# A change to a kernel

A Trainium2 kernel in raw Bass. Each change is traced through the code before it is run; then its result is given, and at the end why.

## The inputs

From the reference program:

~~~python
kernel_name = 'mk_prb_d1_jaxref_r8_8ea115'
_drawn_inputs = setup_inputs
def setup_inputs(seed: int=0):
    np.random.seed(seed)
    _w = jnp.asarray
    def _L0_attn_setup():
        import jax, jax.numpy as jnp
        import numpy as np
        N_EMBD = 128
        N_HEAD = 16
        HEAD_DIM = N_EMBD // N_HEAD
        LATENT_DIM = N_EMBD // 2
        B, T = (4, 256)
        key = jax.random.key(seed)
        ks = jax.random.split(key, 5)
        def init(k, fan_in, fan_out):
            bound = 1.0 / np.sqrt(fan_in)
            return jax.random.uniform(k, (fan_in, fan_out), jnp.float32, -bound, bound)
        return {'x': jax.random.normal(ks[0], (B, T, N_EMBD), jnp.float32), 'Wc_down': init(ks[1], N_EMBD, LATENT_DIM), 'Wq_up': init(ks[2], LATENT_DIM, N_EMBD), 'Wkv_up': init(ks[3], LATENT_DIM, 2 * HEAD_DIM), 'Wc_proj': init(ks[4], N_EMBD, N_EMBD)}
    _L0_attn_in = _L0_attn_setup()
    def _L0_ffn_setup():
        import jax, jax.numpy as jnp
        import numpy as np
        B, S, D, F, E, NS, K = (2, 128, 128, 512, 8, 8, 2)
        FS = F // NS
        key = jax.random.key(seed)
        ks = jax.random.split(key, 8)
        scale = 0.02
        return {'hidden_states': jax.random.normal(ks[0], (B, S, D), jnp.float32), 'gate_W': jax.random.normal(ks[1], (E, D), jnp.float32) * scale, 'w1_e': jax.random.normal(ks[2], (E, D, F), jnp.float32) * scale, 'w3_e': jax.random.normal(ks[3], (E, D, F), jnp.float32) * scale, 'w2_e': jax.random.normal(ks[4], (E, F, D), jnp.float32) * scale, 'w1_s': jax.random.normal(ks[5], (NS, D, FS), jnp.float32) * scale, 'w3_s': jax.random.normal(ks[6], (NS, D, FS), jnp.float32) * scale, 'w2_s': jax.random.normal(ks[7], (NS, FS, D), jnp.float32) * scale}
    _L0_ffn_in = _L0_ffn_setup()
    _d = {'L0_attn_x': _L0_attn_in['x'], 'L0_attn_Wc_down': _L0_attn_in['Wc_down'], 'L0_attn_Wq_up': _L0_attn_in['Wq_up'], 'L0_attn_Wkv_up': _L0_attn_in['Wkv_up'], 'L0_attn_Wc_proj': _L0_attn_in['Wc_proj'], 'L0_ffn_gate_W': _L0_ffn_in['gate_W'], 'L0_ffn_w1_e': _L0_ffn_in['w1_e'], 'L0_ffn_w3_e': _L0_ffn_in['w3_e'], 'L0_ffn_w2_e': _L0_ffn_in['w2_e'], 'L0_ffn_w1_s': _L0_ffn_in['w1_s'], 'L0_ffn_w3_s': _L0_ffn_in['w3_s'], 'L0_ffn_w2_s': _L0_ffn_in['w2_s']}
    _x0 = _d['L0_attn_x']
    _d['L0_attn_x'] = jax.random.normal(jax.random.fold_in(jax.random.key(seed), 1), (8, 512, 128), dtype=_x0.dtype)
    del _x0
    return _d
def setup_inputs(seed=0):
    import zlib
    import numpy as np
    out = dict(_drawn_inputs(seed))
    spreads = {}
    factors = {'L0_attn_Wc_down': 2.803,
     'L0_attn_Wq_up': 8.0,
     'L0_attn_Wkv_up': 2.872,
     'L0_attn_Wc_proj': 2.883,
     'L0_ffn_gate_W': 8.0,
     'L0_ffn_w1_e': 8.0,
     'L0_ffn_w3_e': 8.0,
     'L0_ffn_w2_e': 8.0,
     'L0_ffn_w1_s': 8.0,
     'L0_ffn_w3_s': 8.0,
     'L0_ffn_w2_s': 8.0}
    for name, (base, spread) in spreads.items():
        noise = np.random.default_rng([zlib.crc32(name.encode()), seed]).standard_normal(out[name].shape)
        drawn = base * np.exp(spread * noise) if base else spread * noise
        out[name] = jnp.asarray(drawn.astype(out[name].dtype))
    for name, factor in factors.items():
        out[name] = (out[name] * factor).astype(out[name].dtype)
    return out
~~~

## The kernel

This version passes the check below. Parts that the changes do not touch are left out, as marked.

~~~python
from contextlib import ExitStack
import concourse.bass as bass
from concourse import mybir
F32 = mybir.dt.float32
BF16 = mybir.dt.bfloat16
U32 = mybir.dt.uint32
I32 = mybir.dt.int32
ALU = mybir.AluOpType
ACT = mybir.ActivationFunctionType
AX = mybir.AxisListType
P = 128
D = 128
LAT = 64
HEADS, HD = 16, 8
GROUPS = 4
HG = HEADS // GROUPS
TB = 4
T = TB * P
B = 8
NT = B * TB
N = NT * P
EXPERTS, TOPK = 8, 2
# ... lines 23 to 29 left out
TILES = N * TOPK // P + EXPERTS
# ... lines 31 to 35 left out
PARTS = 3
MROW = 96
STACKED = MROW + PARTS
PAYLOAD = 3 + PARTS
PCOL = {0: 0, 1: 512, 3: 896, 2: 1024}
PCOLS = 1280
A_BANKS = [(3, 0, 1), (3, 1, 1), (3, 2, 1), (3, 3, 1), (2, 0, 1), (2, 1, 1), (2, 2, 1), (2, 3, 1),
# ... lines 43 to 55 stand in the diff
    at = []
    def put(time, *item):
        at.append((time, len(at), item))
# ... lines 59 to 62 left out
    for g in range(GROUPS):
# ... lines 64 to 68 left out
        for i in range(NB):
            put(start + pace["b"] + pace["group"] * i / NB, "b", g, i)
        put(start + pace["pv"], "pv", g)
# ... lines 72 to 78 stand in the diff
                pace["first"] + (pace["end"] - pace["first"]) * (n - early) / (units - early))
    for n in range(units):
# ... lines 81 to 85 left out
        if n:
            put(due(n) + 0.75 * span, "fin", n - 1)
# ... lines 88 to 108 stand in the diff
    return 0 if isinstance(b, int) and b == 0 else each * b + (first - each)
def sequences(eng, run):
    run(0, FIRST)
    with eng.Fori(1, B - 1) as b:
        run(b, MID)
# ... lines 114 to 124 stand in the diff
        def bank(name, shape):
            return ctx.enter_context(nc.psum_tensor(name, shape, F32))
# ... lines 127 to 139 stand in the diff
        w13_now = sb("w13_now", [P, 2, 2, F])
        w2_now = sb("w2_now", [P, 2, FC, D])
        wdown = sb("wdown", [P, P])
        wq = sb("wq", [P, P])
# ... lines 144 to 146 left out
        gwT = sb("gwT", [P, EXPERTS])
        ident = sb("ident", [P, P])
        ident16 = sb("ident16", [P, P], BF16)
        never = sb("never", [P, P], BF16)
        earlier = sb("earlier", [P, P], BF16)
        ones16 = sb("ones16", [P, P], BF16)
        count_i = sb("count_i", [P, P], I32)
        count_f = sb("count_f", [P, P])
        lane_i = sb("lane_i", [P, 1], I32)
# ... lines 156 to 158 left out
        minus_half = sb("minus_half", [P, NT])
        zeros = sb("zeros", [P, P])
        x_all = sb("x_all", [P, NT, D])
        xnT = sb("xnT", [P, N])
        stats = sb("stats", [P, NT, 6])
        meanvar = sb("meanvar", [P, NT, 2])
        vareps = sb("vareps", [P, NT])
        rstd = sb("rstd", [P, NT])
# ... lines 167 to 175 left out
        row_i = sb("row_i", [P, TOPK, NT], I32)
        col_f = sb("col_f", [P, TOPK, NT])
# ... lines 178 to 186 stand in the diff
        experts = sb("experts", [1, TILES], I32)
        ids_now = sb("ids_now", [P, PER], U32)
        gates_now = sb("gates_now", [P, PER])
        latT = sb("latT", [P, T])
        qparts = sb("qparts", [P, PARTS, T], BF16)
        qleft = sb("qleft", [P, T])
        qst = sb("qst", [P, HEADS, T], BF16)
        kleft = sb("kleft", [P, TB, HD])
        krows = sb("krows", [P, TB, P], BF16)
        kst = sb("kst", [P, T], BF16)
        vaug = sb("vaug", [P, TB, 32])
# ... lines 198 to 200 left out
        mT = sb("mT", [PARTS * HG, T], BF16)
        probT = sb("probT", [P, 2, HG, PCOLS])
        hraw = sb("hraw", [P, T])
        dinv = sb("dinv", [P, TB * HG])
        y = sb("y", [P, TB, D])
        yT = sb("yT", [P, T])
# ... lines 207 to 209 left out
        ga = sb("ga", [P, F])
# ... lines 211 to 217 stand in the diff
        room = [spare[:, N + NE * i:N + NE * (i + 1)] for i in range(14)]
        (lshift, lexp, probs, same, first, probs2, second, weight, cumul, rank, thresh, restart, picked,
# ... lines 220 to 225 left out
        xn_dram = nc.dram_tensor("xn_scratch", (N + P, D), F32, kind="Internal").ap()
        r_dram = nc.dram_tensor("routed_scratch", (N + P, D), F32, kind="Internal").ap()
        s_w = [sem(f"weights_loaded_{e}") for e in range(1 + EXPERTS)]
        s_small = sem("small_weights_loaded")
        s_zero = sem("buffers_zeroed")
        s_const = sem("constants_made")
        s_gwT = sem("gate_weights_turned")
        s_gwTs = sem("gate_weights_saved")
        s_xl = [sem(f"x_loaded_{c}") for c in range(B)]
        s_vareps = sem("variance_ready")
        s_rstd = sem("rstd_ready")
# ... lines 237 to 241 left out
        s_lread = sem("logits_read")
# ... lines 243 to 245 left out
        s_spare = sem("routing_done_with_room")
# ... lines 247 to 252 stand in the diff
        s_table = sem("table_ready")
# ... lines 254 to 263 stand in the diff
        s_mparts = sem("maxima_parts_ready")
        s_mT = sem("maxima_turned")
        s_mst = sem("maxima_stored")
        s_m = [sem(f"maxima_loaded_{g}") for g in range(GROUPS)]
        s_b = sem("b_scored")
        s_exp = sem("b_exped")
        s_pv = sem("heads_summed")
# ... lines 271 to 278 stand in the diff
        s_g = sem("g_ready")
# ... lines 280 to 290 left out
        s_res = sem("result_ready")
        s_rl = [sem(f"routed_rows_loaded_{k}") for k in range(2)]
        s_merged = sem("merged")
# ... lines 294 to 301 stand in the diff
            return PER * b - PER
        def staged(b, j):
# ... lines 304 to 311 stand in the diff
            x_tiles = x.rearrange("b (t p) d -> b p t d", p=P)
            out_tiles = out.rearrange("b (t p) d -> b p t d", p=P)
            for c in range(B):
                sp.dma_start(x_all[:, TB * c:TB * c + TB, :], x_tiles[c]).then_inc(s_xl[c], 16)
            sp.dma_start(gw[:], gate_W).then_inc(s_small, 16)
            sp.wait_ge(s_zero, 1)
            sp.dma_start(wdown[:, 0:LAT], Wc_down).then_inc(s_small, 16)
            sp.dma_start(wq[0:LAT, :], Wq_up).then_inc(s_small, 16)
            sp.dma_start(wkv[0:LAT, :], Wkv_up).then_inc(s_small, 16)
            sp.dma_start(wproj[:], Wc_proj).then_inc(s_small, 16)
            for c in range(B):
                sp.wait_ge(s_norm, c + 1)
                rows = xn_dram[c * T:(c + 1) * T, :].rearrange("(t p) d -> p t d", p=P)
                sp.dma_start(rows, xn[:, TB * c:TB * c + TB, :]).then_inc(s_xnst, 16)
# ... lines 326 to 376 left out
            def sequence(b, kind):
# ... lines 378 to 383 left out
                if kind == LAST:
                    sp.wait_ge(s_scat, 16 * (1 + TILES))
                    for c in range(B + 2):
                        if c < B:
                            if c >= 2:
                                sp.wait_ge(s_merged, c - 1)
                            rows = r_dram[c * T:(c + 1) * T, :].rearrange("(t p) d -> p t d", p=P)
                            sp.dma_start(rbuf[:, c % 2, :].rearrange("p (t d) -> p t d", d=D), rows).then_inc(s_rl[c % 2], 16)
                        if 2 <= c < B + 1:
                            sp.wait_ge(s_merged, c - 1)
                            sp.dma_start(out_tiles[c - 2], x_all[:, TB * (c - 2):TB * (c - 1), :]).then_inc(s_out, 16)
                    sp.wait_ge(s_res, B)
                    sp.dma_start(out_tiles[B - 1], x_all[:, TB * (B - 1):TB * B, :]).then_inc(s_out, 16)
            sequences(sp, sequence)
            sp.wait_ge(s_out, 16 * B)
        @block.tensor
        def _(pe):
            def transposes(of, eye, where, done):
                for t in range(TB):
                    last = nc.tensor.transpose(where(t), of(t), eye)
# ... lines 404 to 436 stand in the diff
                        scores_b(b, kind, item)
# ... lines 438 to 458 stand in the diff
                    if n < FC:
                        nc.tensor.matmul(gb[:], w1[:, 0, n * P:(n + 1) * P], xnT[:, bass.ds(b * T, T)], start=True,
# ... lines 461 to 466 left out
                elif what == "u":
                    n = item[1]
                    pe_wait(s_h, units(b) + n)
# ... lines 470 to 480 left out
                elif what == "fin":
# ... lines 482 to 490 left out
                    else:
# ... lines 492 to 496 left out
                        for c in range(FC):
                            last = nc.tensor.matmul(slotb[:, 0:D], hid[:, n % 2, c * P:(c + 1) * P], w2_now[:, j % 2, c, :],
                                                    start=(c == 0), stop=(c == FC - 1))
                        last.then_inc(s_fin, 1)
# ... lines 501 to 505 left out
                elif what == "slot":
                    i = item[1]
                    if i == 0:
                        pe.wait_ge(s_spare, 1)
# ... lines 510 to 517 stand in the diff
                for c in range(FC):
                    last = nc.tensor.matmul(o[:, c * P:(c + 1) * P], w13_now[:, j % 2, which, c * P:(c + 1) * P],
                                            xsT[:, j % 2, :], start=(c == 0), stop=True, skip_group_check=True)
                last.then_inc(done, 1)
# ... lines 522 to 526 left out
            def pe_wait(s, n):
                if not (isinstance(n, int) and n == 0):
                    pe.wait_ge(s, n)
            def scores_a(b, kind, item):
                _, g, i = item
                t, h0, n = A_BANKS[i]
                if (g, i) == (0, 0):
# ... lines 534 to 540 stand in the diff
                diagonal = o[:, 0:n * keys].rearrange("p (h s) -> p h s", h=n)[:, :, t * P:keys]
                nc.tensor.matmul(diagonal, ident16[:], never[:].unsqueeze(1).broadcast_to([P, n, P]), start=False,
                                 stop=True, skip_group_check=True).then_inc(s_a, 1)
            def scores_b(b, kind, item):
                _, g, i = item
# ... lines 546 to 552 stand in the diff
                        w = T - s * P
# ... lines 554 to 559 left out
                else:
                    eye = ident16[:].unsqueeze(1).broadcast_to([P, 2, P])
# ... lines 562 to 586 stand in the diff
                pe.wait_ge(s_norm, c + 1)
# ... lines 588 to 591 left out
                if c == 0:
                    pe.wait_ge(s_gwTs, 1)
                else:
                    logits(c - 1)
            logits(B - 1)
# ... lines 597 to 602 stand in the diff
        @block.scalar
        def _(act):
# ... lines 605 to 607 left out
            for c in range(B):
# ... lines 609 to 618 stand in the diff
                    act.wait_ge(s_lread, 1)
# ... lines 620 to 636 stand in the diff
                    act.wait_ge(s_b, B_ALL * b + NB * g + i + 1)
                    if i == 0:
                        if kind == FIRST and g == 0:
                            act.wait_ge(s_place, 1)
                            act.wait_ge(s_xnst, 16 * (B + 1))
                        if kind != FIRST or g >= 2:
                            act.wait_ge(s_pv, GROUPS * b + max(g - 1, 0))
# ... lines 644 to 661 stand in the diff
                elif what == "g":
# ... lines 663 to 667 left out
                elif what == "xs":
# ... lines 669 to 671 left out
                    nc.scalar.copy(xsT[:, j % 2, :], slotb[:, 0:P]).then_inc(s_xsT, 1)
                elif what == "fin" and item[1] >= FC:
# ... lines 674 to 676 left out
                    nc.scalar.activation(ys[:, j % 3, :], slotb[:, 0:D], ACT.Copy, scale=gates_now[:, j:j + 1]).then_inc(s_ys, 1)
# ... lines 678 to 682 left out
        def _(dve):
            count = {"local": 0, "base": 0}
            def link(ins):
                count["local"] += 1
# ... lines 687 to 693 stand in the diff
                return ap.rearrange("p (e t) -> p e t", e=EXPERTS)
            def spread(ap, n):
                return ap.unsqueeze(2).broadcast_to([ap.shape[0], ap.shape[1], n])
            def tt(o, a, c, op):
# ... lines 698 to 704 stand in the diff
                link(nc.vector.tensor_scalar(by_token(weight), count_f[:, 0:EXPERTS].unsqueeze(1).broadcast_to([P, NT, EXPERTS]),
# ... lines 706 to 719 left out
                tt(by_expert(mask16).rearrange("p e t -> p t e"), by_token(first), by_token(second), ALU.add).then_inc(s_mask, 1)
            def place():
# ... lines 722 to 761 left out
                link(nc.vector.tensor_copy(experts[:], experts_f[:]))
# ... lines 763 to 783 stand in the diff
                link(nc.vector.scalar_tensor_tensor(out=col[:, 0], in0=col[:, 1], scalar=float(P), in1=col[:, 0],
# ... lines 785 to 790 left out
                dve.sem_inc(s_table, 1)
            def do(b, kind, item):
                what = item[0]
                if what == "choose":
# ... lines 795 to 802 stand in the diff
                    dve.wait_ge(s_scat, 16 * (tiles(b) + 1))
                    n = SHARE[kind]
                    nc.vector.tensor_copy(ids_now[:, 0:n], ids[:, bass.ds(tiles(b), n)])
# ... lines 806 to 822 stand in the diff
                    nc.vector.tensor_copy(krows[:, :, 48:72], krows[:, :, 0:24]).then_inc(s_krows, 1)
                elif what == "a":
                    _, g, i = item
                    t, h0, n = A_BANKS[i]
# ... lines 827 to 833 stand in the diff
                    m = nmax[:, :, HG * g:HG * g + HG]
                    dve.wait_ge(s_amax, A_ALL * b + NA * (g + 1))
                    if kind != FIRST or g:
                        dve.wait_ge(s_mT, GROUPS * b + g)
# ... lines 838 to 840 left out
                    tt(mparts[:, :, 2, :], mleft[:], mparts[:, :, 1, :], ALU.subtract).then_inc(s_mparts, 1)
                elif what == "maxima":
                    g = item[1]
# ... lines 844 to 861 stand in the diff
                    if kind != FIRST or n:
# ... lines 863 to 875 left out
                elif what == "merge":
                    c = item[1]
                    dve.wait_ge(s_rl[c % 2], 16 * (c // 2 + 1))
                    rows = x_all[:, TB * c:TB * c + TB, :].rearrange("p t d -> p (t d)")
                    tt(rows, rows, rbuf[:, c % 2, :], ALU.add).then_inc(s_merged, 1)
                elif what == "out":
                    filled(b, kind, item)
# ... lines 883 to 900 stand in the diff
                link(last)
                for t in range(TB * c, TB * c + TB):
                    last = nc.vector.bn_aggr(meanvar[:, t, :], stats[:, t, :])
# ... lines 904 to 917 stand in the diff
            link(nc.vector.tensor_scalar(pad_row[:], lane[:], float(PAD), None, ALU.add))
            link(nc.vector.tensor_scalar(pad_minus[:], pad_row[:], -1.0, None, ALU.mult))
            links["ahead"] = count["local"]
# ... lines 921 to 951 stand in the diff
            def gather(b, j):
                nc.gpsimd.indirect_dma_start(xs[:, j % 3, :], None, xn_dram,
# ... lines 954 to 963 stand in the diff
                    pool.wait_ge(s_ids, b)
                    pool.sem_inc(s_apart, 1)
                    for j in range(3):
                        gather(b, j)
                elif what == "xs":
                    j = item[1] - FC
                    if j + 3 < SHARE[kind]:
                        pool.wait_ge(s_xsT, tiles(b) + j + 1)
                        pool.sem_inc(s_apart, 1)
                        gather(b, j + 3)
                elif what == "fin" and item[1] >= FC:
                    j = item[1] - FC
                    pool.wait_ge(s_ys, tiles(b) + j + 2)
                    pool.sem_inc(s_apart, 1)
# ... lines 978 to 1004 left out
~~~

## The check

Each version is built for the chip and then run in the instruction-level simulator with its race detector on. The run must end, and the outputs must be finite and agree with the reference within bounds. A version can fail by a data race, a semaphore race, a deadlock, NaN or inf, wrong values, a read of memory that it has not written, or a refusal by the build. The simulator fills memory that was never written with NaN and refuses most reads of bytes that still belong to an earlier tile.

## Change 1, to the kernel above

~~~diff
--- before.py
+++ after.py
@@ -43,13 +43,14 @@
            (1, 0, 2), (1, 2, 2), (0, 0, 4)]
 B_BANKS = [(h, 1, (0,)) for h in range(HG)] + [(h, 1, (1, 3)) for h in range(HG)] + [(0, 2, (2,)), (2, 2, (2,))]
 NA, NB = len(A_BANKS), len(B_BANKS)
-RING = 2
+RING = 4
+DEEP = 3
 A_ALL, B_ALL = GROUPS * NA, GROUPS * NB
 FIRST, MID, LAST = "first", "middle", "last"
 SHARE = {FIRST: 0, MID: PER, LAST: REST}
 UNITS = {kind: FC + SHARE[kind] for kind in SHARE}
-PACE = {FIRST: dict(first=14, group=13, turn=14.5, b=20.5, pv=35, heads=37.5, early=3, end=96),
-        MID: dict(first=11, group=13, turn=14.5, b=20.5, pv=35, heads=37.5, early=4, end=92),
+PACE = {FIRST: dict(first=14, group=13, turn=14.5, b=20.5, pv=35, heads=37.5, early=3, end=90),
+        MID: dict(first=11, group=12, turn=13.5, b=19.5, pv=33.5, heads=36, early=4, end=94),
         LAST: dict(first=11, group=11, turn=12.5, b=18.5, pv=31, heads=33.5, early=4, end=66)}
 def plan(kind):
     pace = PACE[kind]
@@ -72,7 +73,8 @@
         put(start + pace["heads"], "heads", g)
     last = pace["first"] + pace["group"] * (GROUPS - 1) + pace["heads"]
     put(last + 2, "turn")
-    put(max(last + 4, pace["end"] - 0.5), "project")
+    put(last + 4, "project")
+    put(last + 6.5, "out")
     units, early = UNITS[kind], pace["early"]
     def due(n):
         return (pace["first"] * n / early if n <= early else
@@ -88,21 +90,23 @@
         put(due(n) + 0.8 * span, "mul", n)
     put(due(units) - 0.6, "fin", units - 1)
     if kind == FIRST:
-        put(11, "choose")
-        put(12, "prefix")
-        put(13, "place")
+        put(0, "choose")
+        put(8, "prefix")
+        put(8.1, "place")
         for i in range(NT):
-            put(16 + 2.3 * i, "slot", i)
-        put(92, "table")
+            put(12 + 2.2 * i, "hot", i)
+            put(12 + 2.2 * (i + 1.5), "slot", i)
+        put(88, "table")
     else:
         put(5, "ids")
     if kind == LAST:
         for c in range(B):
             put(pace["end"] + 3 + c, "merge", c)
-    put(200, "out")
     return [item for _, _, item in sorted(at)]
-def uses_misc(item):
+def in_turn(item):
     return item[0] in ("latent", "query", "keys", "kstack", "maxima", "heads", "turn", "out")
+def in_ring(item):
+    return item[0] in ("a", "b", "pv") or in_turn(item)
 def places(items, wanted):
     return {item: n for n, item in enumerate(i for i in items if wanted(i))}
 def before(b, first, each):
@@ -114,11 +118,11 @@
     run(B - 1, LAST)
 def build(nc, x, Wc_down, Wq_up, Wkv_up, Wc_proj, gate_W, w1_e, w3_e, w2_e, w1_s, w3_s, w2_s, out):
     items = {kind: plan(kind) for kind in (FIRST, MID, LAST)}
-    misc_at = {kind: places(items[kind], uses_misc) for kind in items}
-    MISC_FIRST, MISC_MID = len(misc_at[FIRST]), len(misc_at[MID])
-    ring_items = {kind: [i for i in items[kind] if i[0] in ("a", "b")] for kind in items}
-    ring_at = {kind: {item: n for n, item in enumerate(ring_items[kind])} for kind in items}
-    assert (A_ALL + B_ALL) % RING == 0
+    turn_at = {kind: places(items[kind], in_turn) for kind in items}
+    TURNS = len(turn_at[MID])
+    ring_items = {kind: [i for i in items[kind] if in_ring(i)] for kind in items}
+    ring_at = {kind: places(items[kind], in_ring) for kind in items}
+    assert ring_items[FIRST][-RING:] == ring_items[MID][-RING:]
     with ExitStack() as ctx:
         def sb(name, shape, dt=F32):
             return ctx.enter_context(nc.sbuf_tensor(name, shape, dt))
@@ -127,13 +131,10 @@
         def sem(name):
             return ctx.enter_context(nc.semaphore(name))
         ring = bank("ring", [P, RING, 512])
-        pvb = bank("pvb", [P, 512])
         gb = bank("gb", [P, 512])
         ub = bank("ub", [P, 512])
         acc = bank("acc", [P, 512])
-        misc = bank("misc", [P, 512])
         slotb = bank("slotb", [P, 512])
-        misc16 = misc[:].bitcast(BF16)
         w13 = sb("w13", [P, 1 + EXPERTS, 2, F])
         w1, w3 = w13[:, :, 0, :], w13[:, :, 1, :]
         w2 = sb("w2", [P, 1 + EXPERTS, FC, D])
@@ -178,9 +179,9 @@
         row_f = sb("row_f", [P, TOPK, NT])
         gate_f = sb("gate_f", [P, TOPK, NT])
         payload = sb("payload", [P, TOPK, NT, PAYLOAD], BF16)
-        row_hot = sb("row_hot", [P, 2, TOPK, P], BF16)
-        col_hot = sb("col_hot", [P, 2, TOPK, TILES], BF16)
-        loaded = sb("loaded", [P, 2, TOPK, PAYLOAD, TILES], BF16)
+        row_hot = sb("row_hot", [P, DEEP, TOPK, P], BF16)
+        col_hot = sb("col_hot", [P, DEEP, TOPK, TILES], BF16)
+        loaded = sb("loaded", [P, DEEP, TOPK, PAYLOAD, TILES], BF16)
         ids = sb("ids", [P, TILES], U32)
         gates = sb("gates", [P, TILES])
         experts_f = sb("experts_f", [1, TILES])
@@ -211,7 +212,8 @@
         hid = sb("hid", [P, 2, F])
         ys = sb("ys", [P, 3, D])
         accs = sb("accs", [P, T])
-        rbuf = sb("rbuf", [P, 2, TB * D])
+        found_room = sb("found", [P, PAYLOAD * TILES])
+        rbuf = loaded[:].rearrange("p i k c n -> p (i k c n)").bitcast(F32)[:, 0:2 * TB * D].rearrange("p (k f) -> p k f", k=2)
         spare = probT[:].rearrange("p a h c -> p (a h c)")
         xn = spare[:, 0:N].rearrange("p (t d) -> p t d", d=D)
         NE = NT * EXPERTS
@@ -247,6 +249,7 @@
         s_place = sem("places_ready")
         s_hot = sem("one_hot_tiles_ready")
         s_made0 = sem("constants_begun")
+        s_ident = sem("identity_made")
         s_made = sem("slot_operands_made_vector")
         s_madep = sem("slot_operands_made_pool")
         s_slot = sem("slots_added")
@@ -254,10 +257,12 @@
         s_ids = sem("ids_ready")
         s_lat = sem("latent_ready")
         s_q1 = sem("query_first_part")
+        s_qread = sem("query_read")
         s_q = sem("query_parts_ready")
         s_qst0 = sem("query_parts_stored")
         s_qst = sem("query_stack_loaded")
         s_krows = sem("key_rows_ready")
+        s_kread = sem("keys_read")
         s_kst = sem("key_stack_ready")
         s_a = sem("a_scored")
         s_amax = sem("a_maxed")
@@ -271,8 +276,7 @@
         s_hraw = sem("heads_saved")
         s_y = sem("heads_normed")
         s_yT = sem("yT_ready")
-        s_misc = sem("misc_filled")
-        s_free = sem("misc_read")
+        s_misc = sem("turned_or_product_in_ring")
         s_xs = [sem(f"slot_rows_gathered_{k}") for k in range(3)]
         s_xt = sem("slot_rows_turning")
         s_xsT = sem("slot_rows_turned")
@@ -294,8 +298,8 @@
         s_out = sem("result_stored")
         s_dve = sem("vector_step")
         s_apart = sem("waits_carried")
-        def misc_use(b, kind, item):
-            return before(b, MISC_FIRST, MISC_MID) + misc_at[kind][item]
+        def turns(b, kind, item):
+            return TURNS * b + turn_at[kind][item] + 1
         def units(b):
             return before(b, UNITS[FIRST], UNITS[MID])
         def tiles(b):
@@ -304,8 +308,17 @@
             return 16 * (((PER + 1 - j % 2) // 2) * (b - 1) + j // 2 + 1)
         def gathered(b, j):
             return 16 * (((PER + 2 - j % 3) // 3) * (b - 1) + j // 3 + 1)
-        def scores_out(kind, item):
+        def bank_of(kind, item):
             return ring[:, ring_at[kind][item] % RING, :]
+        def bank16(kind, item):
+            return bank_of(kind, item).bitcast(BF16)
+        def read(b, item):
+            what, g = item[0], item[1] if len(item) > 1 else 0
+            return {"latent": (s_lat, b + 1), "query": (s_qread, b + 1), "keys": (s_kread, b + 1),
+                    "kstack": (s_kst, b + 1), "maxima": (s_mT, GROUPS * b + g + 1), "heads": (s_y, GROUPS * b + g + 1),
+                    "turn": (s_yT, b + 1), "out": (s_res, b + 1), "pv": (s_hraw, GROUPS * b + g + 1),
+                    "a": (s_amax, A_ALL * b + NA * g + item[-1] + 1 if what == "a" else 0),
+                    "b": (s_exp, B_ALL * b + NB * g + item[-1] + 1 if what == "b" else 0)}[what]
         block = ctx.enter_context(nc.Block())
         @block.sync
         def _(sp):
@@ -404,33 +417,28 @@
                 last.then_inc(done, 1)
             def do(b, kind, item):
                 what = item[0]
-                if uses_misc(item):
-                    n = misc_use(b, kind, item)
-                    if item != ("latent",) or kind != FIRST:
-                        pe.wait_ge(s_free, n)
+                if in_ring(item):
+                    k = ring_at[kind][item]
+                    o = bank_of(kind, item)
+                    if k >= RING:
+                        pe.wait_ge(*read(b, ring_items[kind][k - RING]))
+                    elif kind != FIRST:
+                        past = [n for n in range(len(ring_items[MID])) if n % RING == k][-1]
+                        pe.wait_ge(*read(b - 1, ring_items[MID][past]))
                 if what == "latent":
-                    nc.tensor.matmul(misc[:], wdown[:], xnT[:, bass.ds(b * T, T)], start=True, stop=True).then_inc(s_misc, 1)
+                    nc.tensor.matmul(o, wdown[:], xnT[:, bass.ds(b * T, T)], start=True, stop=True).then_inc(s_misc, 1)
                 elif what == "query":
                     pe.wait_ge(s_lat, b + 1)
-                    nc.tensor.matmul(misc[:], wq[:], latT[:], start=True, stop=True).then_inc(s_misc, 1)
+                    nc.tensor.matmul(o, wq[:], latT[:], start=True, stop=True).then_inc(s_misc, 1)
                 elif what == "keys":
                     for t in range(TB):
-                        last = nc.tensor.matmul(misc[:, t * 2 * HD:(t + 1) * 2 * HD], latT[:, t * P:(t + 1) * P],
+                        last = nc.tensor.matmul(o[:, t * 2 * HD:(t + 1) * 2 * HD], latT[:, t * P:(t + 1) * P],
                                                 wkv[:], start=(t == 0), stop=True, skip_group_check=True)
                     last.then_inc(s_misc, 1)
                 elif what == "kstack":
                     pe.wait_ge(s_krows, b + 1)
-                    transposes(lambda t: krows[:, t, :], ident16[:], lambda t: misc16[:, t * P:(t + 1) * P], s_misc)
+                    transposes(lambda t: krows[:, t, :], ident16[:], lambda t: bank16(kind, item)[:, t * P:(t + 1) * P], s_misc)
                 elif what in ("a", "b"):
-                    k = ring_at[kind][item]
-                    past = ring_items[kind][k - RING]
-                    if k < RING:
-                        if kind != FIRST:
-                            pe.wait_ge(s_exp, B_ALL * b)
-                    elif past[0] == "a":
-                        pe.wait_ge(s_amax, A_ALL * b + NA * past[1] + past[2] + 1)
-                    else:
-                        pe.wait_ge(s_exp, B_ALL * b + NB * past[1] + past[2] + 1)
                     if what == "a":
                         scores_a(b, kind, item)
                     else:
@@ -438,21 +446,21 @@
                 elif what == "maxima":
                     pe.wait_ge(s_mparts, GROUPS * b + item[1] + 1)
                     transposes(lambda t: mparts[:, t].rearrange("p i h -> p (i h)"), ident16[:],
-                               lambda t: misc16[0:PARTS * HG, t * P:(t + 1) * P], s_misc)
+                               lambda t: bank16(kind, item)[0:PARTS * HG, t * P:(t + 1) * P], s_misc)
                 elif what == "pv":
-                    pv(b, kind, item[1])
+                    pv(b, item[1], o)
                 elif what == "heads":
                     pe.wait_ge(s_hraw, GROUPS * b + item[1] + 1)
-                    transposes(lambda t: hraw[:, t * P:(t + 1) * P], ident[:], lambda t: misc[:, t * P:(t + 1) * P], s_misc)
+                    transposes(lambda t: hraw[:, t * P:(t + 1) * P], ident[:], lambda t: o[:, t * P:(t + 1) * P], s_misc)
                 elif what == "turn":
                     pe.wait_ge(s_y, GROUPS * (b + 1))
-                    transposes(lambda t: y[:, t, :], ident[:], lambda t: misc[:, t * P:(t + 1) * P], s_misc)
+                    transposes(lambda t: y[:, t, :], ident[:], lambda t: o[:, t * P:(t + 1) * P], s_misc)
                 elif what == "project":
                     pe.wait_ge(s_yT, b + 1)
                     nc.tensor.matmul(acc[:], wproj[:], yT[:], start=False, stop=True, skip_group_check=True).then_inc(s_accfull, 1)
                 elif what == "out":
                     pe.wait_ge(s_accs, b + 1)
-                    transposes(lambda t: accs[:, t * P:(t + 1) * P], ident[:], lambda t: misc[:, t * P:(t + 1) * P], s_misc)
+                    transposes(lambda t: accs[:, t * P:(t + 1) * P], ident[:], lambda t: o[:, t * P:(t + 1) * P], s_misc)
                 elif what == "g":
                     n = item[1]
                     pe_wait(s_gfree, units(b) + n)
@@ -510,8 +518,8 @@
                     pe.wait_ge(s_made, i + 1)
                     pe.wait_ge(s_madep, i + 1)
                     for k in range(TOPK):
-                        ins = nc.tensor.matmul(slotb[:, 0:PAYLOAD * TILES], row_hot[:, i % 2, k, :],
-                                               loaded[:, i % 2, k].rearrange("p c n -> p (c n)"),
+                        ins = nc.tensor.matmul(slotb[:, 0:PAYLOAD * TILES], row_hot[:, i % DEEP, k, :],
+                                               loaded[:, i % DEEP, k].rearrange("p c n -> p (c n)"),
                                                start=(i == 0 and k == 0), stop=(i == NT - 1 and k == TOPK - 1))
                     ins.then_inc(s_slot, 1)
             def expert_product(o, which, j, done):
@@ -534,7 +542,7 @@
                     pe.wait_ge(s_qst, 16 * PARTS * PARTS * (b + 1))
                     pe.wait_ge(s_kst, b + 1)
                 keys = (t + 1) * P
-                o = scores_out(kind, item)
+                o = bank_of(kind, item)
                 for h in range(n):
                     nc.tensor.matmul(o[:, h * keys:(h + 1) * keys], qst[0:MROW, HG * g + h0 + h, t * P:(t + 1) * P],
                                      kst[0:MROW, 0:keys], start=(h == 0), stop=False, skip_group_check=True)
@@ -546,7 +554,7 @@
                 h0, n, key_tiles = B_BANKS[i]
                 if i == 0:
                     pe.wait_ge(s_m[g], 16 * (b + 1))
-                o = scores_out(kind, item)
+                o = bank_of(kind, item)
                 col = 0
                 for h in range(h0, h0 + n):
                     for s in key_tiles:
@@ -562,25 +570,22 @@
                     diagonal = (o.rearrange("p (c w) -> p c w", w=P)[:, 0:4:3, :] if n == 1 else
                                 o.rearrange("p (n c) -> p n c", n=2)[:, :, 0:P])
                 nc.tensor.matmul(diagonal, never[:], eye, start=False, stop=True, skip_group_check=True).then_inc(s_b, 1)
-            def pv(b, kind, g):
+            def pv(b, g, o):
                 pe.wait_ge(s_exp, B_ALL * b + NB * (g + 1))
-                if kind == FIRST and g == 0:
-                    pe.wait_ge(s_lread, 1)
-                pe_wait(s_hraw, GROUPS * b + g)
                 for s in range(TB):
                     for h in range(HG):
                         c = PCOL[s]
-                        last = nc.tensor.matmul(pvb[32 * h:32 * h + 32, s * P:T], vaug[:, s, :],
+                        last = nc.tensor.matmul(o[32 * h:32 * h + 32, s * P:T], vaug[:, s, :],
                                                 probT[:, g % 2, h, c:c + T - s * P], start=(s == 0),
                                                 stop=(s == TB - 1), skip_group_check=True)
                 last.then_inc(s_pv, 1)
-            pe.wait_ge(s_const, 1)
+            pe.wait_ge(s_ident, 1)
             pe.wait_ge(s_small, 16 * 5)
             nc.tensor.transpose(acc[:, 0:EXPERTS], gw[:], ident[0:EXPERTS, 0:EXPERTS]).then_inc(s_gwT, 1)
             def logits(c):
                 pe.wait_ge(s_xnT, c + 1)
                 for t in range(TB * c, TB * c + TB):
-                    last = nc.tensor.matmul(pvb[:, t * EXPERTS:(t + 1) * EXPERTS], xnT[:, t * P:(t + 1) * P], gwT[:],
+                    last = nc.tensor.matmul(slotb[:, t * EXPERTS:(t + 1) * EXPERTS], xnT[:, t * P:(t + 1) * P], gwT[:],
                                             start=(t == 0), stop=True, skip_group_check=True)
                 last.then_inc(s_logits, 1)
             for c in range(B):
@@ -597,6 +602,7 @@
             def sequence(b, kind):
                 if kind == FIRST:
                     pe.wait_ge(s_w[0], 48)
+                    pe.wait_ge(s_const, 1)
                 for item in items[kind]:
                     do(b, kind, item)
             sequences(pe, sequence)
@@ -609,10 +615,7 @@
                 act.wait_ge(s_turn, c + 1)
                 nc.scalar.copy(xnT[:, c * T:(c + 1) * T], (gb, ub)[c % 2][:]).then_inc(s_xnT, 1)
             def filled(b, kind, item):
-                act.wait_ge(s_misc, misc_use(b, kind, item) + 1)
-            def drained(s, n):
-                act.wait_ge(s, n)
-                act.sem_inc(s_free, 1)
+                act.wait_ge(s_misc, turns(b, kind, item))
             def do(b, kind, item):
                 what = item[0]
                 if what == "choose":
@@ -620,17 +623,15 @@
                     nc.scalar.activation(lexp, lshift, ACT.Exp).then_inc(s_lexp, 1)
                 elif what == "latent":
                     filled(b, kind, item)
-                    nc.scalar.copy(latT[:], misc[:]).then_inc(s_lat, 1)
-                    drained(s_lat, b + 1)
+                    nc.scalar.copy(latT[:], bank_of(kind, item)).then_inc(s_lat, 1)
                 elif what == "query":
                     filled(b, kind, item)
                     if kind != FIRST:
                         act.wait_ge(s_qst0, 16 * b)
-                    nc.scalar.copy(qparts[:, 0, :], misc[:]).then_inc(s_q1, 1)
+                    nc.scalar.copy(qparts[:, 0, :], bank_of(kind, item)).then_inc(s_q1, 1)
                 elif what == "kstack":
                     filled(b, kind, item)
-                    nc.scalar.copy(kst[:], misc16[:, 0:T]).then_inc(s_kst, 1)
-                    drained(s_kst, b + 1)
+                    nc.scalar.copy(kst[:], bank16(kind, item)[:, 0:T]).then_inc(s_kst, 1)
                 elif what == "b":
                     _, g, i = item
                     h0, n, key_tiles = B_BANKS[i]
@@ -644,18 +645,17 @@
                     c = PCOL[key_tiles[0]]
                     w = sum(T - s * P for s in key_tiles)
                     nc.scalar.activation(probT[:, g % 2, h0:h0 + n, c:c + w],
-                                         scores_out(kind, item).rearrange("p (h c) -> p h c", h=n), ACT.Exp,
+                                         bank_of(kind, item).rearrange("p (h c) -> p h c", h=n), ACT.Exp,
                                          scale=SCALE).then_inc(s_exp, 1)
                 elif what == "pv":
                     g = item[1]
                     act.wait_ge(s_pv, GROUPS * b + g + 1)
                     if g:
-                        act.wait_ge(s_misc, misc_use(b, kind, ("heads", g - 1)) + 1)
-                    nc.scalar.copy(hraw[:], pvb[:]).then_inc(s_hraw, 1)
+                        act.wait_ge(s_misc, turns(b, kind, ("heads", g - 1)))
+                    nc.scalar.copy(hraw[:], bank_of(kind, item)).then_inc(s_hraw, 1)
                 elif what == "turn":
                     filled(b, kind, item)
-                    nc.scalar.copy(yT[:], misc[:]).then_inc(s_yT, 1)
-                    drained(s_yT, b + 1)
+                    nc.scalar.copy(yT[:], bank_of(kind, item)).then_inc(s_yT, 1)
                 elif what == "out":
                     act.wait_ge(s_accfull, b + 1)
                     nc.scalar.copy(accs[:], acc[:]).then_inc(s_accs, 1)
@@ -687,7 +687,7 @@
                 ins.then_inc(s_dve, 1)
                 dve.wait_ge(s_dve, count["base"] + count["local"])
             def filled(b, kind, item):
-                dve.wait_ge(s_misc, misc_use(b, kind, item) + 1)
+                dve.wait_ge(s_misc, turns(b, kind, item))
             def by_token(ap):
                 return ap.rearrange("p (t e) -> p t e", e=EXPERTS)
             def by_expert(ap):
@@ -698,7 +698,7 @@
                 return nc.vector.tensor_tensor(o, a, c, op)
             def choose():
                 dve.wait_ge(s_logits, B)
-                logits = by_token(pvb[:, 0:NE])
+                logits = by_token(slotb[:, 0:NE])
                 link(nc.vector.tensor_reduce(lmax[:], logits, AX.X, ALU.max))
                 link(tt(by_token(lshift), logits, spread(lmax[:], EXPERTS), ALU.subtract))
                 dve.sem_inc(s_lread, 1)
@@ -763,21 +763,21 @@
                 dve.sem_inc(s_place, 1)
             def spread_lane(n):
                 return lane[:].broadcast_to([P, n])
-            def slot(i):
-                if i >= 2:
-                    dve.wait_ge(s_slot, i - 1)
+            def hot(i):
+                if i >= DEEP:
+                    dve.wait_ge(s_slot, i - DEEP + 1)
                 for k in range(TOPK):
-                    nc.vector.tensor_scalar(row_hot[:, i % 2, k, :], count_f[:], row_f[:, k, i:i + 1], None, ALU.is_equal)
+                    nc.vector.tensor_scalar(row_hot[:, i % DEEP, k, :], count_f[:], row_f[:, k, i:i + 1], None, ALU.is_equal)
                 for k in range(TOPK):
-                    ins = nc.vector.tensor_scalar(col_hot[:, i % 2, k, :], count_f[:, 0:TILES], col_f[:, k, i:i + 1], None,
+                    ins = nc.vector.tensor_scalar(col_hot[:, i % DEEP, k, :], count_f[:, 0:TILES], col_f[:, k, i:i + 1], None,
                                                   ALU.is_equal)
                 link(ins)
                 dve.sem_inc(s_hot, 1)
-                tt(loaded[:, i % 2, 0], col_hot[:, i % 2, 0, :].unsqueeze(1).broadcast_to([P, PAYLOAD, TILES]),
+                tt(loaded[:, i % DEEP, 0], col_hot[:, i % DEEP, 0, :].unsqueeze(1).broadcast_to([P, PAYLOAD, TILES]),
                    spread(payload[:, 0, i, :], TILES), ALU.mult).then_inc(s_made, 1)
             def table():
                 dve.wait_ge(s_slot, NT)
-                found = rbuf[:].rearrange("p a f -> p (a f)")[:, 0:PAYLOAD * TILES]
+                found = found_room[:]
                 link(nc.vector.tensor_copy(found, slotb[:, 0:PAYLOAD * TILES]))
                 dve.sem_inc(s_ys, 1)
                 col = found.rearrange("p (c n) -> p c n", c=PAYLOAD)
@@ -795,8 +795,8 @@
                     choose()
                 elif what == "place":
                     place()
-                elif what == "slot":
-                    slot(item[1])
+                elif what == "hot":
+                    hot(item[1])
                 elif what == "table":
                     table()
                 elif what == "ids":
@@ -806,17 +806,17 @@
                     nc.vector.tensor_copy(gates_now[:, 0:n], gates[:, bass.ds(tiles(b), n)]).then_inc(s_ids, 1)
                 elif what == "query":
                     dve.wait_ge(s_q1, b + 1)
-                    link(tt(qleft[:], misc[:], qparts[:, 0, :], ALU.subtract))
-                    dve.sem_inc(s_free, 1)
+                    link(tt(qleft[:], bank_of(kind, item), qparts[:, 0, :], ALU.subtract))
+                    dve.sem_inc(s_qread, 1)
                     link(nc.vector.tensor_copy(qparts[:, 1, :], qleft[:]))
                     tt(qparts[:, 2, :], qleft[:], qparts[:, 1, :], ALU.subtract).then_inc(s_q, 1)
                 elif what == "keys":
                     filled(b, kind, item)
-                    kv = misc[:, 0:TB * 2 * HD].rearrange("p (t e) -> p t e", t=TB)
+                    kv = bank_of(kind, item)[:, 0:TB * 2 * HD].rearrange("p (t e) -> p t e", t=TB)
                     nc.vector.tensor_copy(vaug[:, :, 0:HD], kv[:, :, HD:2 * HD])
                     link(nc.vector.tensor_copy(krows[:, :, 0:HD], kv[:, :, 0:HD]))
                     link(tt(kleft[:], kv[:, :, 0:HD], krows[:, :, 0:HD], ALU.subtract))
-                    dve.sem_inc(s_free, 1)
+                    dve.sem_inc(s_kread, 1)
                     link(nc.vector.tensor_copy(krows[:, :, HD:2 * HD], kleft[:]))
                     link(tt(krows[:, :, 2 * HD:3 * HD], kleft[:], krows[:, :, HD:2 * HD], ALU.subtract))
                     nc.vector.tensor_copy(krows[:, :, 24:48], krows[:, :, 0:24])
@@ -827,7 +827,7 @@
                     dve.wait_ge(s_a, A_ALL * b + NA * g + i + 1)
                     keys = (t + 1) * P
                     nc.vector.tensor_reduce(nmax[:, t, HG * g + h0:HG * g + h0 + n],
-                                            scores_out(kind, item)[:, 0:n * keys].rearrange("p (h s) -> p h s", h=n), AX.X,
+                                            bank_of(kind, item)[:, 0:n * keys].rearrange("p (h s) -> p h s", h=n), AX.X,
                                             ALU.max, negate=True).then_inc(s_amax, 1)
                 elif what == "split":
                     g = item[1]
@@ -844,18 +844,16 @@
                     filled(b, kind, item)
                     if kind != FIRST or g:
                         dve.wait_ge(s_mst, 16 * (GROUPS * b + g))
-                    link(nc.vector.tensor_copy(mT[:], misc16[0:PARTS * HG, 0:T]))
-                    dve.sem_inc(s_free, 1)
+                    link(nc.vector.tensor_copy(mT[:], bank16(kind, item)[0:PARTS * HG, 0:T]))
                     dve.sem_inc(s_mT, 1)
                 elif what == "heads":
                     g = item[1]
                     filled(b, kind, item)
-                    sums = misc[:].rearrange("p (n r) -> p n r", r=32)
+                    sums = bank_of(kind, item).rearrange("p (n r) -> p n r", r=32)
                     link(nc.vector.reciprocal(dinv[:], sums[:, :, HD]))
                     inverse = dinv[:].rearrange("p (t h) -> p t h", t=TB).unsqueeze(3).broadcast_to([P, TB, HG, HD])
                     link(tt(y[:, :, 32 * g:32 * g + 32].rearrange("p t (h d) -> p t h d", d=HD),
                             sums[:, :, 0:HD].rearrange("p (t h) d -> p t h d", t=TB), inverse, ALU.mult))
-                    dve.sem_inc(s_free, 1)
                     dve.sem_inc(s_y, 1)
                 elif what == "u":
                     n = item[1]
@@ -883,18 +881,16 @@
                     rows = x_all[:, bass.ds(b * TB, TB), :].rearrange("p t d -> p (t d)")
                     if kind == LAST:
                         dve.wait_ge(s_merged, B)
-                    tt(rows, rows, misc[:], ALU.add).then_inc(s_res, 1)
-                    dve.wait_ge(s_res, b + 1)
-                    dve.sem_inc(s_free, 1)
+                    tt(rows, rows, bank_of(kind, item), ALU.add).then_inc(s_res, 1)
             def sequence(b, kind):
                 count["base"] = before(b, links[FIRST], links[MID]) + links["ahead"]
                 count["local"] = 0
                 for item in items[kind]:
                     do(b, kind, item)
                 assert count["local"] == links[kind], (kind, count["local"])
-            each = {"choose": 17, "place": 29, "slot": 1, "table": 7, "query": 2, "keys": 4, "split": 3, "maxima": 1, "heads": 2}
+            each = {"choose": 17, "place": 29, "hot": 1, "table": 7, "query": 2, "keys": 4, "split": 3, "maxima": 1, "heads": 2}
             links = {kind: sum(each.get(i[0], 0) for i in items[kind]) for kind in items}
-            for c in range(B):
+            def moments(c):
                 dve.wait_ge(s_xl[c], 16)
                 for t in range(TB * c, TB * c + TB):
                     last = nc.vector.bn_stats(stats[:, t, :], x_all[:, t, :])
@@ -904,14 +900,20 @@
                 link(last)
                 nc.vector.tensor_scalar(vareps[:, TB * c:TB * c + TB], meanvar[:, TB * c:TB * c + TB, 1], EPS, None,
                                         ALU.add).then_inc(s_vareps, 1)
-            dve.wait_ge(s_gwT, 1)
-            nc.vector.tensor_copy(gwT[:], acc[:, 0:EXPERTS]).then_inc(s_gwTs, 1)
-            for c in range(B):
-                dve.wait_ge(s_rstd, c // 4 + 1)
+            def norm(c):
+                dve.wait_ge(s_rstd, c // 2 + 1)
                 for t in range(TB * c, TB * c + TB):
                     last = nc.vector.tensor_scalar(xn[:, t, :], x_all[:, t, :], meanvar[:, t, 0:1], rstd[:, t:t + 1],
                                                    ALU.subtract, ALU.mult)
                 last.then_inc(s_norm, 1)
+            for c in range(B + 2):
+                if c < B:
+                    moments(c)
+                if c == 4:
+                    dve.wait_ge(s_gwT, 1)
+                    nc.vector.tensor_copy(gwT[:], acc[:, 0:EXPERTS]).then_inc(s_gwTs, 1)
+                if c >= 2:
+                    norm(c - 2)
             dve.wait_ge(s_const, 1)
             nc.vector.tensor_copy(count_f[:], count_i[:])
             link(nc.vector.tensor_copy(lane[:], lane_i[:]))
@@ -921,31 +923,37 @@
             sequences(dve, sequence)
         @block.gpsimd
         def _(pool):
+            nc.gpsimd.memset(ident[:], 0.0).then_inc(s_made0, 1)
+            nc.gpsimd.memset(minus_half[:], -0.5)
             for t in (wdown, wq, wkv, zeros):
                 last = nc.gpsimd.memset(t[:], 0.0)
             last.then_inc(s_zero, 1)
-            for t in (ident, never, krows, vaug):
-                nc.gpsimd.memset(t[:], 0.0)
-            nc.gpsimd.memset(earlier[:], 1.0)
-            nc.gpsimd.memset(ones16[:], 1.0)
-            nc.gpsimd.memset(minus_half[:], -0.5)
-            nc.gpsimd.iota(count_i[:], pattern=[[1, P]], base=0, channel_multiplier=0)
-            nc.gpsimd.iota(lane_i[:], pattern=[[0, 1]], base=0, channel_multiplier=1).then_inc(s_made0, 1)
             pool.wait_ge(s_made0, 1)
             nc.gpsimd.affine_select(out=ident[:], in_=ident[:], compare_op=ALU.not_equal, fill=1.0, base=0,
-                                    pattern=[[-1, P]], channel_multiplier=1)
+                                    pattern=[[-1, P]], channel_multiplier=1).then_inc(s_ident, 1)
+            def power(c):
+                pool.wait_ge(s_vareps, c + 2)
+                both = slice(TB * c, TB * (c + 2))
+                nc.gpsimd.tensor_tensor(rstd[:, both], vareps[:, both], minus_half[:, both], ALU.pow).then_inc(s_rstd, 1)
+            power(0)
+            for t in (never, krows, vaug):
+                nc.gpsimd.memset(t[:], 0.0)
+            power(2)
+            nc.gpsimd.memset(earlier[:], 1.0)
+            nc.gpsimd.memset(ones16[:], 1.0).then_inc(s_made0, 1)
+            power(4)
+            nc.gpsimd.iota(count_i[:], pattern=[[1, P]], base=0, channel_multiplier=0)
+            nc.gpsimd.iota(lane_i[:], pattern=[[0, 1]], base=0, channel_multiplier=1)
+            power(6)
+            pool.wait_ge(s_made0, 2)
             nc.gpsimd.affine_select(out=never[:], in_=never[:], compare_op=ALU.is_ge, fill=NEVER, base=0,
                                     pattern=[[-1, P]], channel_multiplier=1)
             nc.gpsimd.affine_select(out=earlier[:], in_=earlier[:], compare_op=ALU.is_gt, fill=0.0, base=0,
                                     pattern=[[1, P]], channel_multiplier=-1)
             nc.gpsimd.memset(krows[:, :, MROW:STACKED], 1.0)
-            nc.gpsimd.memset(vaug[:, :, HD:HD + 1], 1.0).then_inc(s_made0, 1)
-            pool.wait_ge(s_made0, 2)
+            nc.gpsimd.memset(vaug[:, :, HD:HD + 1], 1.0)
+            pool.wait_ge(s_ident, 1)
             nc.gpsimd.tensor_copy(ident16[:], ident[:]).then_inc(s_const, 1)
-            for h in range(2):
-                pool.wait_ge(s_vareps, 4 * (h + 1))
-                half = slice(h * NT // 2, (h + 1) * NT // 2)
-                nc.gpsimd.tensor_tensor(rstd[:, half], vareps[:, half], minus_half[:, half], ALU.pow).then_inc(s_rstd, 1)
             nc.gpsimd.memset(qst[:].rearrange("p h t -> p (h t)").bitcast(F32), 0.0).then_inc(s_zero, 1)
             rows = r_dram.rearrange("(p r) d -> p r d", p=P)
             pool.dma_start(rows, zeros[:].unsqueeze(1).broadcast_to([P, (N + P) // P, P])).then_inc(s_scat, 16)
@@ -954,10 +962,10 @@
                                              bass.IndirectOffsetOnAxis(ids_now[:, j:j + 1], 0)).then_inc(s_xs[j % 3], 16)
             def do(b, kind, item):
                 what = item[0]
-                if what == "slot":
+                if what == "hot":
                     i = item[1]
                     pool.wait_ge(s_hot, i + 1)
-                    nc.gpsimd.tensor_tensor(loaded[:, i % 2, 1], col_hot[:, i % 2, 1, :].unsqueeze(1).broadcast_to([P, PAYLOAD, TILES]),
+                    nc.gpsimd.tensor_tensor(loaded[:, i % DEEP, 1], col_hot[:, i % DEEP, 1, :].unsqueeze(1).broadcast_to([P, PAYLOAD, TILES]),
                                             payload[:, 1, i, :].unsqueeze(2).broadcast_to([P, PAYLOAD, TILES]),
                                             ALU.mult).then_inc(s_madep, 1)
                 elif what == "ids":
~~~

### Trace

1. Hunks in order.
- Constants: RING 2→4, DEEP=3, PACE.
- Plan: "project" and "out" earlier; "hot" split from "slot"; in_turn and in_ring.
- Build: pvb and misc dropped. Hot buffers DEEP deep, `found_room` added, rbuf aliases `loaded`.
- Semaphores: s_ident, s_qread and s_kread added, s_free dropped; `read()` gives each bank's reader.
- PE: one ring wait, every product into `o`, logits into slotb, first wait on s_ident.
- ACT and DVE: bank_of, turns; hot(); moments and norm interleaved.
- Pool: constants reordered, `power(c)` four times, "hot" item.

2. PSUM. ring takes four banks, plus gb, ub, acc and slotb: eight. PAYLOAD*TILES = 6*72 = 432 columns, within one bank of 512.

3. Does the ring guard its banks? Items are 44 a, 40 b, 4 pv, and 14 turned (latent, query, keys, kstack, 4 maxima, 4 heads, turn, out): 102. k=4 waits for the reader of k=0 in the same bank. k=101 (out) waits for 97. In MID, k=0 takes past=100, k=1 101, k=2 98, k=3 99. The last four are pv 3, heads 3, turn, out: MID times 80.5, 83, 85, 89.5, with the last b at 77.3; FIRST 88, 90.5, 92.5, 97, with the last b at 85.2. The assert holds. "query" has two readers, ACT and then DVE; DVE waits s_q1, and s_qread follows its linked subtraction, so both are finished.

4. Can PE wait on a reader that itself waits on later PE work? ACT's pv g needs heads g-1, at 12g+24 in relative time against pv at 12g+33.5. ACT's b g needs pv g-2, at 12g+9.5 against 12g+19.5. DVE's hot(i) needs slot(i-3), placed at 12+2.2(i-1.5), before hot(i). slot(i) follows hot(i) by 3.3. No cycle among these.

5. s_misc: TURNS is 14 in every kind, so value 14b+position+1 matches PE's single ordered stream of increments. No other engine raises it.

6. pv into a ring bank: s=0 starts each of four quadrants over all of T, the later s accumulate. This agrees with the Trainium skill's PSUM page, where first_mm clears a bank by quadrant. hraw copies the bank after s_pv, and PE's heads waits s_hraw.

7. Logits in slotb: start only at t==0 of chunk 0, other columns disjoint. choose reads after s_logits=8, and slot 0 waits s_spare. The prefix lines are left out; its operand comes from the mask, which is made after the logits are read.

8. rbuf over loaded: 3*2*6*72 = 2592 bf16 = 1296 fp32, and 1024 are needed. Its first DMA waits for all scatters, which follow ids, table and s_slot=32. The last reads of loaded are over. found_room is written by table before it is read. Space shrinks by the 8 KiB rbuf and grows by about 5 KiB.

9. hot(i) for i=3 waits s_slot 1. Slot 0's matmul needed s_made and s_madep 1, so Pool has finished reading col_hot slot 0. For i=31 the wait is 29, slot 28, and 28%3 = 31%3 = 1. Closed.

10. "project" moved: the shared-expert fins end at 89.4 in FIRST against 94.5; in MID early=4 ends them long before 87. yT is written at turn, two units before project. In LAST the merges run at 69 to 76 and out at 84 waits s_merged 8.

11. DVE preamble: c=2 runs moments(2) then norm(0), which needs s_rstd 1, given after s_vareps 2. c=4 waits s_gwT, which needs s_ident and s_small; SP's loads need s_zero 1, raised before power(0). norm(7) needs s_rstd 4, s_vareps 8 being complete. No deadlock.

12. Pool preamble, operand by operand. `memset(ident).then_inc(s_made0, 1)` comes first, then `nc.gpsimd.memset(minus_half[:], -0.5)` with no increment, then four memsets of which the last raises s_zero. Pool waits s_made0 1, which only proves ident. affine_select on ident is then safe. never, krows, vaug and earlier are zeroed or set before the ones16 increment, and `pool.wait_ge(s_made0, 2)` precedes their next writes. ident16 waits s_ident. Those are covered.

13. Who proves minus_half before power(0) reads `minus_half[:, both]`? Pool's waits up to there are s_made0 1 and s_vareps 2. s_made0 1 is raised by the instruction ahead of the memset. s_vareps 2 comes from DVE after s_xl[0] and s_xl[1], which SP issues before its own `sp.wait_ge(s_zero, 1)`; DVE has waited on neither s_zero nor s_ident. So no chain from the memset's completion reaches power(0).

14. Could program order on Pool close that? Before the change, minus_half was set ahead of the iota that raised s_made0, and Pool waited on it. The Trainium skill's GPSIMD page says completion of a Pool instruction does not hold back the next one. It marks stale reads for partitions owned by a different core; here each core reads its own 16 partitions, so the silicon risk is less plain. The kernel's waits before affine_select and before the ident16 copy, both partition-aligned as well, show the discipline that same-engine read-after-write takes a semaphore. power(0) lacks it. power(2) and later share the gap: the next Pool wait on one of Pool's own later increments is s_made0 2, after power(6).

15. Weighing: ring, turns, aliasing and plan close with real counts. The open place is the write of minus_half against its read in power(0), ordered by issue only. A detector that asks for a completion wait within an engine should report it in the preamble, before any other effect. The remaining doubt is whether it counts Pool's program order as enough. The forecast is a data race on minus_half.

Verdict before the run: it fails with a data race (chance of passing: 30 in 100).

### Result

The version failed with a data race.

~~~text
RaceCondition: Single-core race (core 0)
READ(minus_half) without proper synchronization with prior op WRITE(minus_half) which is Pool instruction #6, but this READ is only synchronized with Pool instructions through #5.
Prior Instruction I-5533 :  PL Memset out=[dt.float32@minus_half_set:[[32, 128], [1, 32]]] mode=Const constant=3204448256 
Current Instruction I-5543 :  PL TensorTensor wait:S[variance_ready]>=2 out=[dt.float32@rstd_set:[[32, 128], [1, 8]]] in=[dt.float32@vareps_set:[[32, 128], [1, 8]], dt.float32@minus_half_set:[[32, 128], [1, 8]]] op=AluOpType.pow  update:S[rstd_ready]++1
~~~

## Trying a fix

Steps 12 to 14 found it: minus_half is Pool instruction #6, and power(0)'s TensorTensor is synchronized only through #5, the ident memset that raises s_made0. A repair must put the minus_half write under s_made0 1; swapping the two memsets does so without a new wait.

~~~diff
--- before.py
+++ after.py
@@ -924,6 +924,6 @@
         @block.gpsimd
         def _(pool):
+            nc.gpsimd.memset(minus_half[:], -0.5)
             nc.gpsimd.memset(ident[:], 0.0).then_inc(s_made0, 1)
-            nc.gpsimd.memset(minus_half[:], -0.5)
             for t in (wdown, wq, wkv, zeros):
                 last = nc.gpsimd.memset(t[:], 0.0)
~~~

With minus_half first, Pool's wait for s_made0 1 covers its write as well as that of ident, before all four power calls. The counts stay 1 and 2, no semaphore is added and space is unchanged. The never, krows, vaug and earlier writes remain under s_made0 2. The remaining risk is a second fault in the new ring, in rbuf over loaded, or behind a left-out line, since the run stopped in the preamble. Chance of passing: 75 in 100.

The patched version passed the check.

The run confirms that the preamble race is gone and that no second fault appears in the check; the patched version was not run on a chip. The patch cures the fault: `s_made0` 1 now follows both writes. It gives up no part of the change. Raising `s_made0` on the `minus_half` memset instead would likewise cover both. The sentence that a repair must put the write under `s_made0` 1 is too strict: a wait for `s_zero` 1 before `power(0)`, whose increment is raised later on Pool than the write, would cover it too. Neither alternative was run.

## Why change 1 failed

For this check, a Pool read of what Pool wrote needs an explicit drain, or a wait, direct or through another engine, on an increment raised by the write or by a later Pool compute instruction. In the report, `power(0)` has such a wait only for Pool instructions through #5, and the write is #6. Before the change, the later iota's increment and Pool's wait on it protected the write.

The Trainium skill's GPSIMD page describes stale reads when a different core wrote the partitions. Here each core reads what it wrote, so that hazard does not apply. No chip run shows whether the missing wait does harm there; the failure shown is the check's.

The trace in hindsight. Step 13 decided it. The result settles the doubt in steps 14 and 15: Pool program order alone does not satisfy the detector. The pass of the patched version bears out the ring, turns and aliasing of steps 3 to 9 as far as the check reaches.

Step 14 is false in "power(2) and later share the gap". `power(2)` waits for `s_vareps` 4, which DVE raises after `norm(0)` has waited for `s_rstd` 1, an increment of `power(0)`, later on Pool than the memset. Only `power(0)` is open.

Step 1 is false in "every product into `o`": `project` still writes `acc`, and the "g" products still write `gb`.

Step 7 leaned on left-out prefix lines.

Step 8 is false in "shrinks by the 8 KiB rbuf and grows by about 5 KiB". rbuf was 2\*512\*4 = 4096 bytes; the growth is 512+288+1728+1728 = 4256 bytes, a net gain of 160.

To carry over. When a Pool preamble without an explicit drain is reordered, check for each write that an increment raised by it or by a later Pool compute instruction is waited on, directly or through another engine, before its first reader. An increment on the instruction just ahead proves nothing about it to this checker.
